# A change to a kernel

A Trainium2 kernel in raw Bass. Each change is traced through the code before it is run; then its result is given, and at the end why.

## The inputs

From the reference program:

~~~python
kernel_name = 'mk_seq_postln_d1_jaxref_r8_d602ba'
_drawn_inputs = setup_inputs
def setup_inputs(seed: int=0):
    np.random.seed(seed)
    _w = jnp.asarray
    def _L0_attn_setup():
        import jax, jax.numpy as jnp
        import numpy as np
        DIM = 128
        N_HEADS = 16
        B, T = (2, 256)
        key = jax.random.key(seed)
        ks = jax.random.split(key, 9)
        s = 1.0 / np.sqrt(DIM)
        return {'x': jax.random.normal(ks[0], (B, T, DIM), dtype=jnp.float32), 'Wq': jax.random.normal(ks[1], (DIM, DIM), dtype=jnp.float32) * s, 'bq': jnp.zeros((DIM,), dtype=jnp.float32), 'Wk': jax.random.normal(ks[2], (DIM, DIM), dtype=jnp.float32) * s, 'bk': jnp.zeros((DIM,), dtype=jnp.float32), 'Wv': jax.random.normal(ks[3], (DIM, DIM), dtype=jnp.float32) * s, 'bv': jnp.zeros((DIM,), dtype=jnp.float32), 'Wo': jax.random.normal(ks[4], (DIM, DIM), dtype=jnp.float32) * s, 'bo': jnp.zeros((DIM,), dtype=jnp.float32)}
    _L0_attn_in = _L0_attn_setup()
    def _L0_ffn_setup():
        import jax, jax.numpy as jnp
        import numpy as np
        B, S, D, E, F = (2, 128, 128, 14, 256)
        key = jax.random.key(seed)
        k0, k1, k2, k3 = jax.random.split(key, 4)
        h = jax.random.normal(k0, (B, S, D), jnp.float32)
        gate_w = jax.random.normal(k1, (E, D), jnp.float32) * 0.02
        w1 = jax.random.normal(k2, (E, D, F), jnp.float32) * (1.0 / np.sqrt(D).astype(np.float32))
        b1 = jnp.zeros((E, F), jnp.float32)
        w2 = jax.random.normal(k3, (E, F, D), jnp.float32) * (1.0 / np.sqrt(F).astype(np.float32))
        b2 = jnp.zeros((E, D), jnp.float32)
        return {'h': h, 'gate_w': gate_w, 'w1': w1, 'b1': b1, 'w2': w2, 'b2': b2}
    _L0_ffn_in = _L0_ffn_setup()
    _d = {'L0_attn_x': _L0_attn_in['x'], 'L0_attn_Wq': _L0_attn_in['Wq'], 'L0_attn_bq': _L0_attn_in['bq'], 'L0_attn_Wk': _L0_attn_in['Wk'], 'L0_attn_bk': _L0_attn_in['bk'], 'L0_attn_Wv': _L0_attn_in['Wv'], 'L0_attn_bv': _L0_attn_in['bv'], 'L0_attn_Wo': _L0_attn_in['Wo'], 'L0_attn_bo': _L0_attn_in['bo'], 'L0_ffn_gate_w': _L0_ffn_in['gate_w'], 'L0_ffn_w1': _L0_ffn_in['w1'], 'L0_ffn_b1': _L0_ffn_in['b1'], 'L0_ffn_w2': _L0_ffn_in['w2'], 'L0_ffn_b2': _L0_ffn_in['b2']}
    _x0 = _d['L0_attn_x']
    _d['L0_attn_x'] = jax.random.normal(jax.random.fold_in(jax.random.key(seed), 1), (8, 512, 128), dtype=_x0.dtype)
    del _x0
    return _d
def setup_inputs(seed=0):
    import zlib
    import numpy as np
    out = dict(_drawn_inputs(seed))
    spreads = {'L0_attn_bq': (0.0, 0.63),
     'L0_attn_bk': (0.0, 0.8),
     'L0_attn_bv': (0.0, 0.1),
     'L0_attn_bo': (0.0, 0.1),
     'L0_ffn_b1': (0.0, 0.348),
     'L0_ffn_b2': (0.0, 0.1)}
    factors = {}
    for name, (base, spread) in spreads.items():
        noise = np.random.default_rng([zlib.crc32(name.encode()), seed]).standard_normal(out[name].shape)
        drawn = base * np.exp(spread * noise) if base else spread * noise
        out[name] = jnp.asarray(drawn.astype(out[name].dtype))
    for name, factor in factors.items():
        out[name] = (out[name] * factor).astype(out[name].dtype)
    return out
~~~

## The kernel

This version passes the check below. Parts that the changes do not touch are left out, as marked.

~~~python
from contextlib import ExitStack
import concourse.bass as bass
from concourse import mybir
ALU = mybir.AluOpType
ACT = mybir.ActivationFunctionType
AX = mybir.AxisListType
F32 = mybir.dt.float32
F32R = mybir.dt.float32r
BF16 = mybir.dt.bfloat16
I32 = mybir.dt.int32
U32 = mybir.dt.uint32
def post_ln_attention_moe(nc, x, xT, WqT, bq, WkT, bk, WvT, bv, WoT, bo, gateT, w1, b1T, w2, b2, out):
    B, T, D = x.shape
    P = 128
    H = 16
    HD = D // H
    NQ = T // P
    NG = H // 4
    E, _, F = w1.shape
    FC = F // P
    NTOK = B * T
    TILES = NTOK // P
    TOPK = 2
    REG = NTOK + P
    ROW = D + 4
# ... lines 26 to 28 left out
    RING = 4
# ... lines 30 to 37 left out
    FULL = 32
# ... lines 39 to 44 left out
    NBANK = 10
    NUNIT = 5
    EB = NQ * E
    with ExitStack() as ctx:
# ... lines 49 to 63 left out
        DG = D + E
# ... lines 65 to 73 left out
        PER = NQ * TOPK * D
        side = sb("side", [P, 3 * PER])
        part = {n: side[:, T // 2 * at:T // 2 * (at + 1)].bitcast(BF16)
                for at, n in enumerate(("q_1", "q_2", "q_3", "k_1", "k_2", "k_3"))}
# ... lines 78 to 82 left out
        vst = sb("vst", [P, NQ, H, 48])
        nmax = sb("nmax", [P, NG, 16])
        nmrows = sb("nmrows", [P, 2, 32], BF16)
        probs = sb("probs", [P, 2, 2, 5 * T])
# ... lines 87 to 89 left out
        o_sb = sb("o_sb", [P, TB, 32])
# ... lines 91 to 100 left out
        x1s = [[sb(f"x1_{parity}_{choice}", [P, NQ, ROW]) for choice in ("first", "second")]
               for parity in ("even", "odd")]
        xr = sb("xr", [P, TILES * D])
# ... lines 104 to 110 left out
        rank = sb("rank", [P, NQ, E])
# ... lines 112 to 149 left out
        def fin_o(q):
            home = vst[:].rearrange("p i h w -> p (i h w)") if q < 3 else \
                side[:] if q < KNOWN else experts[:].rearrange("p e f -> p (e f)")
            at = (q % 3) * PER
# ... lines 154 to 164 left out
        psum = ctx.enter_context(nc.psum_tensor("psum", [P, 8, T], F32))
        ps_s = psum[:, 0:4, :].rearrange("p (s k) t -> p s k t", s=2)
        ps_t = psum[:, 4:6, :]
        ps_o = psum[:, 6, :]
        ps_m = psum[:, 7, :]
        S = {n: sem(n) for n in """
# ... lines 171 to 178 left out
            stats_ready aggr_ready vpe_ready rstd_ready moff_link moff_ready x1_ready x1_ids x1b_ready xr_copied
# ... lines 180 to 185 left out
        ITEMS = ("ot", "q", "k", "va", "vb", "on", "woa", "wob", "rk")
        filled = {n: sem(n + "_filled") for n in ITEMS if n not in ("ot", "on")}
        drained = {n: sem(n + "_drained") for n in ITEMS if n not in ("q", "k")}
        xs_loaded = [sem(f"xs_loaded_{r}") for r in range(STEP)]
        scattered = [sem(f"scattered_{parity}") for parity in ("even", "odd")]
        y_scattered = [sem(f"y_scattered_{r}") for r in range(STEP)]
# ... lines 192 to 234 stand in the diff
            return LINKS_POOL * min(b, KNOWN) + 2 * max(b - KNOWN, 0)
        def closing(b):
            return b == B - 1
        def last_group(b, c):
            return closing(b) and c == NG - 1
        def ahead(b, c, n):
            return b + (c + n) // NG, (c + n) % NG
        def owner(b, c, item):
# ... lines 243 to 262 stand in the diff
                body(b, b % 2)
        def multiply(eng, c):
            first = HD * (c - 1)
            eng.tensor_tensor(o_sb[:, :, first:first + 2 * HD].rearrange("p n (two d) -> p n two d", two=2),
                              ov[:].rearrange("p n (two w) -> p n two w", two=2)[:, :, :, 0:HD],
                              rz[:].unsqueeze(3).to_broadcast([P, TB, 2, HD]), ALU.mult).then_inc(S["o_ready"], 1)
        def lookup(engine, row, top, j):
            at = j if j < FULL else j - FULL
            _, found = nc.values_load_multi_w_load_instructions(
                tile_ei[j >= FULL][row:row + 1, at:at + LOOK], engines=(engine,), min_val=0, max_val=top,
# ... lines 273 to 283 left out
        def late(engine, j, n):
            first = j - lags(engine, j)[n]
# ... lines 286 to 306 left out
        def tile_live(j, count=NT):
            return 0 <= j < count
        def seg(g, j):
            h = g % 2
            at = {0: h * T, 1: 2 * T + h * T, 3: 2 * T + h * T + 3 * P, 2: 4 * T + h * 2 * P}[j]
            return at, T - P * j
        def pad_rows(eng, engine, first, end):
            eng.wait_ge(S["free_known"], 1)
            _, rows = nc.values_load_multi_w_load_instructions(
# ... lines 316 to 321 left out
        def _(sp):
# ... lines 323 to 350 left out
            def load_stacks(b, c, odd):
                if b == 0 and c == 0:
                    return
                if not (b == 0):
                    sp.wait_ge(S["st_filled"], (b - 1) * NBANK * NG + (c + 1) * NBANK)
# ... lines 356 to 363 left out
            def send_maxima(b, c):
                _, oc, n = owner(b, c, "m")
                sp.wait_ge(S["m_turned"], n + 1)
                if live(b):
                    sp.wait_ge(S["st_filled"], (b * NG + c) * NBANK + 1)
# ... lines 369 to 371 left out
            def store_part(b, name, n, odd):
# ... lines 373 to 378 left out
                first = 4 * HD if b == 0 else 0
                sp.dma_start(rows[first:P], part[f"{name}_{n}"][first:P, :].unsqueeze(1).to_broadcast(
                    [P - first, rows.shape[1], T])).then_inc(S[name + "_stored"], 16)
            def store_parts(b, name, odd):
                if name == "q" or not (b == 1):
                    for cc in range(NG):
                        taken = b if name == "q" else b - 1
                        if cc == 0:
                            taken = taken - 1
                        if not (taken == 0):
                            sp.wait_ge(qk_loaded[cc], taken * 48)
                for n in (1, 2, 3):
                    store_part(b, name, n, odd)
            def load_tiles(first, end):
                for j in range(first, end):
                    if (j - first) % LOOK == 0:
                        found = lookup(mybir.EngineType.SP, 1, DUMP, j)
                    if j >= STEP:
                        sp.wait_ge(y_scattered[j % STEP], 16 * (j // STEP))
                    sp.dma_start(xs[:, j % STEP, :], xs_dram[bass.ds(found[(j - first) % LOOK], P), :]
                                 ).then_inc(xs_loaded[j % STEP], 16)
            def body(b, odd):
                for c in range(NG):
                    nb, ncg = ahead(b, c, 3)
                    if live(nb):
# ... lines 404 to 406 left out
                    if live(owner(b, c, "m")[0]):
# ... lines 408 to 425 left out
                    if c == 1 and live(b) and live(b + 1):
                        sp.wait_ge(filled["vb"], b + 1)
                        sp.dma_start(xTv_sb[:], xT[bass.ds(b + 1, 1)].rearrange("b d t -> (b d) t")
                                     ).then_inc(S["xTv_loaded"], 16)
                    if c == 2 and live(b):
                        if not (b == 0):
                            sp.wait_ge(S["xbo_ready"], b)
                        sp.dma_start(xb[:, :, 0:D], x[bass.ds(b, 1)].rearrange("b (i p) d -> p (b i) d", p=P)
                                     ).then_inc(S["x_loaded"], 16)
                    if c == 0 and b == B:
                        sp.wait_ge(S["tables_ready"], 1)
                        for parity in range(2):
                            sp.wait_ge(scattered[parity], KNOWN // 2 * NQ * TOPK * 16)
                        load_tiles(0, STEP)
                    if c == 2 and live(b - 1):
                        sp.wait_ge(S["x1_ready"], b * NQ)
                        sp.dma_start(xr[:, bass.ds((b - 1) * T, T)].rearrange("p (i d) -> p i d", i=NQ),
                                     x1s[1 - odd][0][:, :, 0:D]).then_inc(S["xr_copied"], 16)
            for n in (1, 2, 3):
                store_part(0, "k", n, 0)
                store_part(0, "q", n, 0)
            batches(body)
            load_tiles(STEP, STEP + OUT_FIRST)
# ... lines 449 to 467 left out
            sp.wait_ge(S["pv_filled"], NG * B)
# ... lines 469 to 486 left out
        def _(pool):
# ... lines 488 to 545 left out
            def positions(b, odd):
                pool.wait_ge(drained["rk"], b + 1)
                link, n = S["place_link"], placed_by(b)
                pool.tensor_tensor(placed[:], hot[:], rank[:].unsqueeze(1).to_broadcast([P, TOPK, NQ, E]), ALU.mult
                                   ).then_inc(link, 1)
                pool.wait_ge(link, n + 1)
                pool.tensor_tensor(placed[:, :, :, 0:7], placed[:, :, :, 0:7], placed[:, :, :, 7:E], ALU.add
                                   ).then_inc(link, 1)
                pool.wait_ge(link, n + 2)
                pool.tensor_tensor(placed[:, :, :, 0:3], placed[:, :, :, 0:3], placed[:, :, :, 3:6], ALU.add
                                   ).then_inc(link, 1)
                pool.wait_ge(link, n + 3)
                pool.tensor_tensor(placed[:, :, :, 0:1], placed[:, :, :, 0:1], placed[:, :, :, 1:2], ALU.add
                                   ).then_inc(link, 1)
                pool.tensor_tensor(placed[:, :, :, 2:3], placed[:, :, :, 2:3], placed[:, :, :, 6:7], ALU.add
                                   ).then_inc(link, 1)
                pool.wait_ge(link, n + 5)
                pool.tensor_tensor(posf[:].unsqueeze(3), placed[:, :, :, 0:1], placed[:, :, :, 2:3], ALU.add
                                   ).then_inc(link, 1)
                pool.wait_ge(link, n + LINKS_POOL)
                if not (b < 2):
                    pool.wait_ge(scattered[odd], (b - odd) * (NQ * TOPK * 8))
# ... lines 568 to 584 stand in the diff
                                    (4, pr[:, 2 * T:4 * T].rearrange("p (n t) -> p n t", t=T)[:, :, 3 * P:4 * P]),
                                    (5, pr[:, 4 * T:5 * T].rearrange("p (n t) -> p n t", t=2 * P)[:, :, 0:P])):
                                pool.wait_ge(S["exp_done"], n + 5 * p + upto)
                                pool.affine_select(out=view, in_=view, compare_op=ALU.is_ge, fill=0.0, base=0,
                                                   pattern=[[0, view.shape[1]], [1, P]], channel_multiplier=-1
                                                   ).then_inc(S["masked"], 1)
                            send_rows(b, c, p, odd)
                            if closing(b) and (c, p) == (2, 0):
                                place_ids(b - 1, 1 - odd)
                            if closing(b) and (c, p) in LAST["early"]:
                                send(b - 1, 1 - odd, LAST["early"][c, p])
                            if c == 0 and p == 0 and live(b - 1):
# ... lines 597 to 608 left out
            def scale_output(b, c):
                pairs = (b * NG + c) // 2
                pool.wait_ge(S["rz_ready"], pairs + 1)
                if c == 1 and b > 0:
                    pool.wait_ge(drained["on"], b)
                multiply(pool, c)
            def add_bias(b):
                pool.wait_ge(S["x_loaded"], 16 * (b + 1))
                if not (b == 0):
                    pool.wait_ge(drained["wob"], b)
                else:
                    pool.wait_ge(S["bo_folded"], 1)
                pool.wait_ge(drained["vb"], b + 1)
                pool.tensor_tensor(xbo[:], xb[:], bo_bc[:].unsqueeze(1).to_broadcast([P, NQ, DG]),
                                   ALU.add).then_inc(S["xbo_ready"], 1)
            def place_ids(b, odd):
# ... lines 625 to 628 left out
                for k in range(TOPK):
                    pool.tensor_copy(x1s[odd][k][:, :, D:D + 1].bitcast(I32), slot[:, k, :].unsqueeze(2)
                                     ).then_inc(S["x1_ids"], 1)
                pool.wait_ge(S["x1_ids"], TOPK * (b + 1))
                pool.tensor_scalar(slot[:], slot[:], float(T * TOPK), None, ALU.add).then_inc(S["slot_ready"], 1)
            def send_rows(b, c, p, odd):
# ... lines 635 to 642 stand in the diff
                    pool.wait_ge(S["x1_ids"], TOPK * (b + 1))
                    pool.wait_ge(S["x1b_ready"], b + 1)
                for n in these:
                    k, i = n // NQ, n % NQ
                    pool.indirect_dma_start(
                        xs_dram, bass.IndirectOffsetOnAxis(pos[:, odd, k, i:i + 1], 0), x1s[odd][k][:, i, :], None,
                        bounds_check=DUMP - 1).then_inc(scattered[odd], 16)
            def put_out(first, end):
                for j in range(first, end):
# ... lines 652 to 658 left out
            def spread(n):
                these = SPREADS[n]
                at, count = these[0], len(these)
# ... lines 662 to 673 left out
        def _(act):
            def exp_bank(b, c, k):
                n = (b * NG + c) * NBANK + k
                act.wait_ge(S["st_filled"], n + 1)
                if k == 0 and not (b * NG + c < 2):
                    act.wait_ge(S["pv_first"], b * NG + c - 1)
                if k == 2 and not (b * NG + c < 2):
                    act.wait_ge(S["pv_filled"], b * NG + c - 1)
                p, kk = k // 5, k % 5
                act.activation(probs[:, c % 2, p, kk * T:(kk + 1) * T], ps_t[:, k % 2, :], ACT.Exp,
                               scale=SCALE).then_inc(S["exp_done"], 1)
# ... lines 685 to 695 left out
            def keep_values(b, item):
                first = 0 if item == "va" else 2
                halves = ps_m[:, 0:2 * DG].rearrange("p (i w) -> p i w", i=2)
                act.wait_ge(filled[item], b + 1)
# ... lines 700 to 703 left out
                if item == "va" and not (b == 0):
                    act.wait_ge(S["xbo_ready"], b)
                act.activation(xb[:, first:first + 2, D:DG], halves[:, :, D:DG], ACT.Copy
                               ).then_inc(drained[item], 1)
            def layernorm_rows(b, rows, odd):
                if not (b < 2):
                    act.wait_ge(scattered[odd], (b - odd) * (NQ * TOPK * 8))
                    act.wait_ge(S["xr_copied"], 16 * (b - 1))
                act.wait_ge(S["moff_ready"], b + 1)
                for i in rows:
                    act.activation(x1s[odd][0][:, i, 0:D], y[:, i, 0:D], ACT.Identity, bias=moff[:, i:i + 1],
                                   scale=rstd_of(b)[:, i:i + 1]).then_inc(S["x1_ready"], 1)
# ... lines 716 to 736 stand in the diff
                        if b == B and (c, k) == (0, 0):
                            act.wait_ge(S["iota_ready"], 7)
                            act.activation(hT_sb[:, 1, 0:1], tile_no[:], ACT.Gelu)
                        if b == B:
                            for j in TAIL["act"].get((c, k), ()):
# ... lines 742 to 757 left out
            def step(j):
# ... lines 759 to 764 left out
                if tile_live(j):
# ... lines 766 to 768 left out
                    for ch in range(FC):
                        last = act.activation(hT_sb[:, j % RING, P * ch:P * ch + P], psum[:, 2 + j % 2, P * ch:P * ch + P],
                                              ACT.Gelu, bias=expert(j)[:, B1_AT + ch:B1_AT + ch + 1])
                    last.then_inc(S["gelu_done"], 1)
# ... lines 773 to 787 left out
            def scale_rows(q, rows):
                for n in rows:
                    at = xr[:, q * T + P * n:q * T + P * n + P]
# ... lines 791 to 801 left out
        def _(pe):
            def columns(out, stationary, moving, **flags):
                for g in range(4):
                    last = pe.matmul(out[32 * g:32 * g + 32], stationary[:, 32 * g:32 * g + 32], moving,
                                     skip_group_check=True, **flags)
# ... lines 807 to 811 left out
            def score_unit(b, c, u):
# ... lines 813 to 823 left out
                for x in range(2):
                    bank = ps_s[:, (c + u) % 2, x, :]
                    for t, at in UNIT_PARTS[u]:
                        first, w = TWO * t + STRIP * x, TWO * t + STRIP * (x + 1)
# ... lines 828 to 831 left out
                    masked = TWO - STRIP * x
                    t, at = UNIT_PARTS[u][-1]
                    end = at + TWO * (t + 1)
# ... lines 835 to 840 left out
                    for g in range(4):
                        last = pe.matmul(diag_blocks[32 * g:32 * g + 32], bident[:, 0:STRIP],
                                         bmask[:, 0:len(UNIT_PARTS[u]), 0:masked], start=False, stop=True,
                                         skip_group_check=True)
                    last.then_inc(S["s_filled"], 1)
            def score_bank(b, c, k):
                n = (b * NG + c) * NBANK + k
                if k == 0:
                    pe.wait_ge(S["m_rows"], 32 * (b * NG + c + 1))
                if not (n < 2):
                    pe.wait_ge(S["exp_done"], n - 1)
                pair, kk = k // 5, k % 5
                for g in (2 * pair, 2 * pair + 1):
                    for j in range(NQ):
                        at, w = seg(g, j)
                        if at // T == kk:
                            last = columns(ps_t[:, k % 2, at % T:at % T + w],
                                           kst[:, c, g % 2, pair, P * j:P * j + P],
                                           qst[:, c, pair, P * j:T], start=True, stop=True)
                            if last_group(b, c):
# ... lines 861 to 886 stand in the diff
                    pe.wait_ge(S["wq_loaded" if name == "q" else "wk_loaded"], 16)
                pe.wait_ge(S["xT_loaded"], 16 * (b + 1))
                whole_or_columns(b, bank, (wq_sb if name == "q" else wk_sb)[:], xT_sb[:], True
                                 ).then_inc(filled[name], 1)
            def take_off(b, name, n, bank):
# ... lines 892 to 894 left out
                whole_or_columns(b, bank, nident[:], part[f"{name}_{n}"][:], False
                                 ).then_inc(S[name + "_left"], 1)
            def shared(b, c, k, item, odd):
                ob, oc, n = owner(b, c, item)
# ... lines 899 to 904 stand in the diff
                    pe.wait_ge(drained[prev[0]], prev[1])
                if item in ("q", "k"):
                    if item == "k" and b == 0:
                        pe.wait_ge(S["bo_folded"], 1)
                    project(ob, item, ps_m)
                    return
                halves = ps_m[:, 0:2 * DG].rearrange("p (i w) -> p i w", i=2)
                if item in ("va", "vb"):
                    if ob == 0 and item == "va":
                        pe.wait_ge(S["weights_loaded"], 16)
                    pe.wait_ge(S["xTv_loaded"], 16 * (ob + 1))
                    for n in range(2):
                        i = n if item == "va" else n + 2
                        last = columns(halves[:, n, :], xTv_sb[:, P * i:P * i + P], wv_sb[:], start=True, stop=True)
                if item in ("woa", "wob"):
                    if closing(ob) and item == "woa":
                        pe.wait_ge(S["tables_ready"], 1)
                    pe.wait_ge(drained["on"], ob + 1)
                    for n in range(2):
                        i = n if item == "woa" else n + 2
                        last = columns(halves[:, n, :], onT_sb[:, P * i:P * i + P], wo_sb[:], start=True, stop=True)
                if item == "rk":
                    if ob == 0:
                        pe.wait_ge(S["const_ready"], 4)
                    pe.wait_ge(S["hot_ready"], ob + 1)
                    columns(ps_m[:, 0:EB], tri[:], hotb[:].rearrange("p i e -> p (i e)"), start=True, stop=False)
                    for i in range(NQ):
                        behind = NQ - i
                        last = columns(ps_m[:, E * (i + 1):EB + E].rearrange("p (n e) -> p n e", e=E), ones[:],
                                       hotb[:, i:i + 1, :].to_broadcast([P, behind, E]), start=False,
                                       stop=(i == NQ - 1))
                last.then_inc(filled[item], 1)
            def body(b, odd):
                for c in range(NG):
                    sb_, sc_ = ahead(b, c, 2)
                    pb_, pc_ = ahead(b, c, -1)
                    if b == -1 and c == 2:
                        pe.wait_ge(S["st_zeroed"], 2)
                        pe.wait_ge(S["idents_ready"], 2)
# ... lines 944 to 950 stand in the diff
                        if live(b):
                            score_bank(b, c, k)
                        pv_at = PV_LAST if b == B else PV_AT
                        if k in pv_at and live(pb_):
                            pv(pb_, pc_, pv_at[k])
                        if (b, c) == (0, 2) and k in FOLD_AT:
                            fold(FOLD_AT[k])
                        if b == B:
                            for j in TAIL["pe"].get((c, k), ()):
# ... lines 960 to 970 stand in the diff
            def turn_table(n):
                if n == 0:
                    pe.wait_ge(drained["rk"], B - 1)
                    pe.wait_ge(S["first_link"], FIRST_STEPS)
                else:
                    pe.wait_ge(drained["rk"], B)
# ... lines 977 to 982 left out
            def fold(part):
                if part == 0:
                    pe.wait_ge(drained["vb"], 1)
# ... lines 986 to 988 left out
                if part == 1:
                    pe.wait_ge(S["w_turned_out"], 1)
                    pe.wait_ge(S["gate_centred"], 1)
                    for n in range(2):
                        last = pe.matmul(ps_m[:, E * n:E * n + E], turned_w[:, n, :], wv_sb[:, D:DG],
                                         start=True, stop=True)
                    last.then_inc(S["gate_folded"], 1)
# ... lines 996 to 1000 left out
            def step(j):
                first, second = late("pe", j, 0), late("pe", j, 1)
                if tile_live(j):
# ... lines 1004 to 1007 left out
                    else:
                        pe.wait_ge(S["s_reduced"], NUNIT * NG * B)
                        pe.wait_ge(S["experts_loaded"], 16 * 5)
                    pe.transpose(psum[:, j % 2, 0:P], xs[:, r, 0:D], ident[:]).then_inc(S["xsT_filled"], 1)
                if tile_live(first):
                    pe.wait_ge(S["xsT_copied"], first + 1)
                    pe.wait_ge(S["w_copied"], first + 1)
                    if first >= 2:
                        pe.wait_ge(S["gelu_done"], first - 1)
                    for ch in range(FC):
                        last = pe.matmul(psum[:, 2 + first % 2, P * ch:P * ch + P], expert(first)[:, P * ch:P * ch + P],
                                         xsT[:, first % RING, :], start=True, stop=True)
                    last.then_inc(S["h_filled"], 1)
                if tile_live(second):
# ... lines 1022 to 1032 left out
                    for ch in range(FC):
                        last = pe.matmul(y_bank(second), hT_sb[:, second % RING, P * ch:P * ch + P],
# ... lines 1035 to 1037 left out
            def warm_up():
                pe.wait_ge(S["scratch_src"], 4)
                for _ in range(5):
                    pe.matmul(ps_o, filler[:, 0, 0:P], filler[:, 0, 0:T], start=True, stop=True,
                              skip_group_check=True)
# ... lines 1043 to 1095 left out
        def _(dve):
# ... lines 1097 to 1152 left out
            def reduce_unit(b, c, u):
# ... lines 1154 to 1156 left out
                for t, at in UNIT_PARTS[u]:
                    last = dve.tensor_reduce(nmax[:, c, 2 * t:2 * t + 2], ps[:, :, at:at + TWO * (t + 1)], AX.X,
                                             ALU.max, negate=True)
                last.then_inc(S["s_reduced"], 1)
            def normalise(b, c, by_dve):
                pairs = (b * NG + c) // 2
                dve.wait_ge(S["pv_filled"], b * NG + c + 1)
                if not (pairs < 1):
                    dve.wait_ge(S["o_ready"], pairs)
                dve.transpose(ov[:].rearrange("p n w -> p (n w)"), ps_o).then_inc(drained["ot"], 1)
                dve.wait_ge(drained["ot"], pairs + 1)
                halves = ov[:].rearrange("p n (two w) -> p n two w", two=2)
                dve.reciprocal(rz[:].unsqueeze(3), halves[:, :, :, HD:HD + 1]).then_inc(S["rz_ready"], 1)
                if by_dve:
                    dve.wait_ge(S["rz_ready"], pairs + 1)
                    multiply(dve, c)
            def turn_rows(b):
                if not (b == 0):
                    dve.wait_ge(filled["wob"], b)
                dve.wait_ge(S["o_ready"], NG // 2 * (b + 1))
                dve.transpose(onT_sb[:], o_sb[:].rearrange("p n w -> p (n w)")).then_inc(drained["on"], 1)
# ... lines 1178 to 1201 left out
            def last_bias():
                dve.wait_ge(S["x_loaded"], 16 * B)
                dve.wait_ge(drained["wob"], B - 1)
                dve.wait_ge(drained["vb"], B)
                dve.tensor_tensor(xbo[:], xb[:], bo_bc[:].unsqueeze(1).to_broadcast([P, NQ, DG]),
                                  ALU.add).then_inc(S["xbo_ready"], 1)
            def statistics(b, rows):
                dve.wait_ge(drained["woa" if rows[0] == 0 else "wob"], b + 1)
                for i in rows:
                    dve.bn_stats(st[:, i, :], y[:, i, 0:D]).then_inc(S["stats_ready"], 1)
# ... lines 1212 to 1214 left out
                    dve.bn_aggr(mv[:, i, :], st[:, i, :]).then_inc(S["aggr_ready"], 1)
            def shared(b, c, item, odd):
# ... lines 1217 to 1222 stand in the diff
                    halves = ps_m[:, 0:2 * DG].rearrange("p (i w) -> p i w", i=2)
                    dve.wait_ge(filled[item], ob + 1)
                    if item == "woa":
                        dve.wait_ge(S["xbo_ready"], ob + 1)
                        if not (ob == 0):
                            dve.wait_ge(S["lg_link"], ob)
                    dve.tensor_tensor(y[:, first:first + 2, :], halves, xbo[:, first:first + 2, :], ALU.add
                                      ).then_inc(done, 1)
                if item == "rk":
                    dve.wait_ge(filled["rk"], ob + 1)
                    dve.wait_ge(S["top_link"], NTOP * (ob + 1))
                    dve.tensor_tensor(rank[:], ps_m[:, 0:EB].rearrange("p (i e) -> p i e", i=NQ),
                                      nxt[:].unsqueeze(1).to_broadcast([P, NQ, E]), ALU.add
                                      ).then_inc(S["rank_link"], 1)
                    dve.wait_ge(S["rank_link"], ob + 1)
                    dve.tensor_tensor(nxt[:], nxt[:], ps_m[:, EB:EB + E], ALU.add).then_inc(done, 1)
            def logits(b):
                dve.wait_ge(drained["wob"], b + 1)
# ... lines 1241 to 1246 left out
            def top_part(b, part):
                link = S["top_link"]
                if part == 0:
                    dve.wait_ge(drained["woa"], b + 1)
                    dve.wait_ge(drained["wob"], b + 1)
                    for i in range(NQ):
                        dve.max(best[:, b * NQ + i, :], y[:, i, D:DG]).then_inc(link, 1)
                if part == 1:
                    for i in range(NQ):
                        top_wait(b, i + 1)
                        dve.max_index(best_at[:, i, :], best[:, b * NQ + i, :], y[:, i, D:DG]).then_inc(link, 1)
                if part == 2:
                    top_wait(b, 2 * NQ)
                    if not (b == 0):
                        dve.wait_ge(S["place_link"], placed_by(b - 1) + 1)
                    dve.tensor_tensor(hot[:], column[:].unsqueeze(1).to_broadcast([P, TOPK, NQ, E]),
                                      best_at[:, :, 0:TOPK].rearrange("p i k -> p k i").unsqueeze(3).to_broadcast(
                                          [P, TOPK, NQ, E]), ALU.is_equal).then_inc(link, 1)
                if part == 3:
                    top_wait(b, NTOP)
                    dve.tensor_tensor(hotb[:], hot[:, 0], hot[:, 1], ALU.add).then_inc(S["hot_ready"], 1)
                if part == 4 and b == B - 1:
                    dve.wait_ge(S["lg_link"], B)
                    dve.tensor_tensor(top_v[:], best[:, :, 0:TOPK], rstd[:].unsqueeze(2).to_broadcast([P, TILES, TOPK]),
                                      ALU.mult).then_inc(link, 1)
                    top_wait(b, NTOP + 1)
                    every = lgm[:].rearrange("p (t e) -> p t e", e=E)
                    dve.tensor_tensor(every, every, top_v[:, :, 0:1].to_broadcast([P, TILES, E]),
                                      ALU.subtract).then_inc(link, 1)
                    dve.tensor_tensor(dm[:], top_v[:, :, 1], top_v[:, :, 0], ALU.subtract).then_inc(link, 1)
            def counts():
                return dve.tensor_tensor(tabs[:, 0, :], nxt[:], reg0[:], ALU.subtract)
            def tiles(table, last_part):
# ... lines 1280 to 1347 left out
            def step(j):
# ... lines 1349 to 1358 left out
                if tile_live(j):
# ... lines 1360 to 1363 left out
                    if j == WR // 2:
                        dve.wait_ge(S["st_filled"], NBANK * NG * B)
# ... lines 1366 to 1380 left out
            def rank_part(b, part, odd):
                link, n = S["place_link"], placed_by(b)
                if part == 0:
                    dve.wait_ge(S["pos_ready"], b)
                    dve.wait_ge(drained["rk"], b + 1)
# ... lines 1386 to 1395 left out
            def body(b, odd):
                for c in range(NG):
# ... lines 1398 to 1400 left out
                    sb_, sc_ = ahead(b, c, 2)
                    for k in range(NBANK):
                        if k in UNIT_AT and live(sb_):
                            reduce_unit(sb_, sc_, UNIT_AT[k])
                            if UNIT_AT[k] == NUNIT - 1:
                                split_maxima(sb_, sc_)
                        parity, ot_at, back = OT_LAST if b == B else OT_AT
                        if k == ot_at and live(ahead(b, c, back)[0]) and c % 2 == parity:
# ... lines 1409 to 1425 stand in the diff
                        if (c, k) == IDS_AT and b == B:
# ... lines 1427 to 1435 stand in the diff
                            for j in TAIL["dve"].get((c, k), ()):
# ... lines 1437 to 1443 stand in the diff
                            first_table(1)
                        if closing(b) and (c, k) == TABLE_AT[3]:
# ... lines 1446 to 1457 left out
            dve.wait_ge(S["xr_copied"], 16 * B)
            for q in range(B + 1):
# ... lines 1460 to 1464 left out
                if g >= 0:
# ... lines 1466 to 1468 left out
                    for n in range(NQ):
                        dve.bn_stats(fin_st[:, g % 2, n, :], xr[:, g * T + P * n:g * T + P * n + P]).then_inc(S["fin_moments"], 1)
# ... lines 1471 to 1519 left out
~~~

## The check

Each version is built for the chip and then run in the instruction-level simulator with its race detector on. The run must end, and the outputs must be finite and agree with the reference within bounds. A version can fail by a data race, a semaphore race, a deadlock, NaN or inf, wrong values, a read of memory that it has not written, or a refusal by the build. The simulator fills memory that was never written with NaN and refuses most reads of bytes that still belong to an earlier tile.

## Change 1, to the kernel above

~~~diff
--- before.py
+++ after.py
@@ -192,43 +192,52 @@
         o_loaded = [sem(f"o_loaded_{q}") for q in range(B)]
         out_stored = sem("out_stored")
         qk_loaded = [sem(f"qk_loaded_{c}") for c in range(NG)]
-        MISC = {
-            (0, 2): "q", (0, 9): "va",
-            (1, 1): "vb", (1, 3): "woa", (1, 5): "wob",
-            (2, 4): "rk", (3, 2): "k"}
-        PART_STEP = 2
+        PART_STEP = 3
         UNIT_AT = {1: 0, 3: 1, 5: 2, 7: 3, 9: 4}
         STRIP = 32
         TWO = 2 * STRIP
         UNIT_PARTS = ([(7, 0)], [(6, 0), (0, 7 * TWO)], [(5, 0), (1, 6 * TWO)], [(4, 0), (2, 5 * TWO)], [(3, 0)])
-        PV_AT = {4: (0,), 8: (1, 3, 2)}
-        PV_LAST = {6: (0,), 9: (1, 3, 2)}
+        PIECES = {"0a": (0, 0, T // 2), "0b": (0, T // 2, T), "1": (1, P, T), "3": (3, 3 * P, T), "2": (2, 2 * P, T)}
+        PV_AT = {3: ("0a",), 5: ("0b",), 7: ("1",), 9: ("3", "2")}
+        PV_LAST = {6: ("0a", "0b"), 9: ("1", "3", "2")}
         PV_MASKS = {0: 4, 1: 4, 3: 5, 2: 6}
         PV_EXPS = {0: 7, 1: 9, 3: 9, 2: 10}
-        OT_AT = (0, 8, -1)
-        ON_AT = (1, 1)
+        OT_AT = (1, 0, -2)
         OT_LAST = (1, 0, -2)
         FOLD_AT = {0: 0, 3: 1, 6: 2}
-        SHARED_AT = {(1, 4): "woa", (1, 6): "wob", (2, 5): "rk"}
-        STATS_AT = {(1, 5): (0, 1), (1, 7): (2, 3)}
-        AGGR_AT = (1, 8)
+        STEADY = {
+            "misc": {(0, 1): "q", (0, 9): "va", (1, 1): "vb", (1, 3): "rk_late", (1, 6): "woa", (1, 8): "wob", (2, 1): "k"},
+            "on": (1, 3),
+            "shared": {(1, 4): "rk_late", (1, 6): "woa", (1, 8): "wob"},
+            "stats": {(1, 7): (0, 1), (1, 9): (2, 3)}, "aggr": (2, 0),
+            "top": {(2, 6): (0,), (3, 4): (1,)}, "top_late": {(0, 2): (2,), (0, 6): (3,)},
+            "ln": {(3, 0): (0, 1), (3, 2): (2, 3)}, "copy": (3, 6), "rank": None}
+        OPENING = dict(STEADY, misc={(0, 1): "q", (0, 9): "va", (1, 1): "vb", (3, 1): "k"})
+        CLOSING = {
+            "misc": {(0, 9): "va", (1, 1): "vb", (1, 3): "rk_late", (1, 6): "woa", (1, 8): "wob", (2, 9): "rk"},
+            "on": (1, 3),
+            "shared": {(1, 4): "rk_late", (1, 7): "woa", (1, 9): "wob", (3, 0): "rk"},
+            "stats": {(1, 8): (0, 1), (2, 0): (2, 3)}, "aggr": (2, 1),
+            "top": {(2, 1): (0,), (2, 3): (1,), (2, 4): (2,), (2, 5): (3,)}, "top_late": {(0, 2): (2,), (0, 6): (3,)},
+            "ln": {(2, 6): (0, 1), (2, 8): (2, 3)}, "copy": (3, 0), "rank": (3, 0)}
+        ENDING = {
+            "misc": {(1, 3): "woa", (1, 5): "wob", (2, 4): "rk"},
+            "on": None,
+            "shared": {(1, 4): "woa", (1, 6): "wob", (2, 5): "rk"},
+            "stats": {(1, 5): (0, 1), (1, 7): (2, 3)}, "aggr": (1, 8),
+            "top": {(1, 8): (0,), (2, 0): (1,), (2, 1): (2,), (2, 2): (3,), (3, 4): (4,)}, "top_late": {},
+            "ln": {(2, 6): (0, 1), (2, 8): (2, 3)}, "copy": (3, 1), "rank": (2, 6)}
         LOGITS_AT = (2, 2)
-        RANK_AT = (2, 6)
-        LN_AT = {(2, 6): (0, 1), (2, 8): (2, 3)}
-        TOP_AT = {(1, 8): (0,), (2, 0): (1,), (2, 1): (2,), (2, 2): (3,), (3, 4): (4,)}
         NTOP = 2 * NQ + 1
         LINKS_POOL = 6
         LAST = {
-            "ln": {(2, 4): (0, 1), (2, 6): (2, 3)},
-            "copy": (2, 8),
-            "scatter": {(0, 0): (2,), (0, 1): (3, 4), (1, 0): (5, 6), (1, 1): (7,)},
+            "scatter": {(1, 1): (0, 1), (2, 0): (2, 3, 4, 5), (2, 1): (6, 7)},
             "early": {(2, 1): range(TOPK * NQ)}}
         TABLE_AT = ((2, 0), (3, 0), (3, 7), (3, 8))
         BIAS_AT = (0, 3)
         IDS_AT = (0, 4)
         OFFSET_AT = (2, 1)
-        SCATTER_NEXT = {(3, 1): (0, 1)}
-        SCATTER_AT = {(0, 0): (2,), (0, 1): (3,), (1, 0): (4,), (1, 1): (5,), (2, 0): (6,), (2, 1): (7,)}
+        SCATTER_AT = {(1, 1): (0,), (2, 0): (1, 2), (2, 1): (3,), (3, 0): (4, 5), (3, 1): (6, 7)}
         def live(b):
             return 0 <= b < B
         def placed_by(b):
@@ -243,20 +252,17 @@
             if item == "m":
                 bb, cc = ahead(b, c, 1)
                 return bb, cc, bb * NG + cc
-            bb = b + {"q": 1, "k": 2, "va": 0, "vb": 0}.get(item, -1)
+            bb = b + {"q": 1, "k": 2, "va": 0, "vb": 0, "rk_late": -2}.get(item, -1)
             return bb, None, bb
-        ORDER = sorted(MISC)
+        def plan(b):
+            return OPENING if b < 1 else ENDING if b == B else CLOSING if closing(b) else STEADY
+        PRODUCTS = [(bb, at, plan(bb)["misc"][at]) for bb in range(-1, B + 1) for at in sorted(plan(bb)["misc"])]
         def before(b, c, k):
-            n = ORDER.index((c, k))
-            bb = b
-            for _ in range(3 * len(ORDER)):
-                n -= 1
-                if n < 0:
-                    n, bb = len(ORDER) - 1, bb - 1
-                item = MISC[ORDER[n]]
-                ob, _, count = owner(bb, ORDER[n][0], item)
+            n = PRODUCTS.index((b, (c, k), plan(b)["misc"][c, k]))
+            for bb, at, item in reversed(PRODUCTS[:n]):
+                ob, _, count = owner(bb, at[0], item)
                 if live(ob):
-                    return item, count + 1
+                    return item.removesuffix("_late"), count + 1
             return None
         def batches(body):
             for b in range(-1, B + 1):
@@ -568,17 +574,17 @@
                 pool.tensor_copy(pos[:, odd, :, :], posf[:]).then_inc(S["pos_ready"], 1)
             def body(b, odd):
                 for c in range(NG):
-                    if c == 3 and live(b) and live(b - 1) and not closing(b):
-                        positions(b - 1, 1 - odd)
                     if live(b):
                         n = (b * NG + c) * NBANK
                         for p in range(2):
-                            if p == 1 and c == 0 and live(b - 1):
+                            if p == 0 and c == 1 and live(b - 1):
                                 scale_output(b - 1, 3)
-                            if p == 1 and c == 2 and not closing(b):
+                            if p == 0 and c == 3 and not closing(b):
                                 scale_output(b, 1)
-                            if c == 1 and p == 1 and live(b - 1):
+                            if c == 2 and p == (0 if closing(b) else 1) and live(b - 1):
                                 reciprocal_spread(b - 1)
+                            if c == 1 and p == 1 and live(b - 2) and b < B:
+                                positions(b - 2, odd)
                             pr = probs[:, c % 2, p, :]
                             for upto, view in () if last_group(b, c) else (
                                     (4, pr[:, 0:4 * T].rearrange("p (n t) -> p n t", t=T)[:, :, 0:P]),
@@ -635,8 +641,6 @@
                 at = LAST["scatter"] if closing(b) else SCATTER_AT
                 if (c, p) in at and live(b - 2):
                     send(b - 2, odd, at[c, p])
-                if (c, p) in SCATTER_NEXT and live(b - 1) and not closing(b):
-                    send(b - 1, 1 - odd, SCATTER_NEXT[c, p])
             def send(b, odd, these):
                 if 0 in these:
                     pool.wait_ge(S["pos_ready"], b + 1)
@@ -716,21 +720,22 @@
             def body(b, odd):
                 for c in range(NG):
                     for k in range(NBANK):
-                        item = MISC.get((c, k - 1) if k else (c - 1, NBANK - 1))
+                        misc = plan(b)["misc"]
+                        item = misc.get((c, k - 1) if k else (c - 1, NBANK - 1))
                         if item in ("va", "vb") and live(owner(b, c, item)[0]):
                             keep_values(owner(b, c, item)[0], item)
                         for name in ("q", "k"):
                             for n in (1, 2, 3):
-                                if MISC.get((c, k - 1 - PART_STEP * (n - 1))) == name:
+                                if misc.get((c, k - 1 - PART_STEP * (n - 1))) == name:
                                     ob = owner(b, c, name)[0]
                                     if live(ob) and not (ob == 0):
                                         take_part(ob, name, n, ps_m)
                         if live(b):
                             exp_bank(b, c, k)
-                        ln_at = LAST["ln"] if closing(b) else LN_AT
+                        ln_at = plan(b)["ln"]
                         if (c, k) in ln_at and live(b - 1):
                             layernorm_rows(b - 1, ln_at[c, k], 1 - odd)
-                        if (c, k) == (LAST["copy"] if closing(b) else (3, 1)) and live(b - 1):
+                        if (c, k) == plan(b)["copy"] and live(b - 1):
                             act.wait_ge(S["x1_ready"], NQ * b)
                             act.activation(x1s[1 - odd][1][:, :, 0:D], x1s[1 - odd][0][:, :, 0:D], ACT.Copy
                                            ).then_inc(S["x1b_ready"], 1)
@@ -861,26 +866,28 @@
                                 last = columns(ps_t[:, k % 2, at % T:at % T + P], bmask[:, 0, :], bident[:],
                                                start=False, stop=True)
                 last.then_inc(S["st_filled"], 1)
-            def pv(b, c, tiles):
+            def pv(b, c, pieces):
                 n = b * NG + c
                 if last_group(b, c):
-                    pe.wait_ge(S["exp_done"], NBANK * n + max(PV_EXPS[j] for j in tiles))
+                    pe.wait_ge(S["exp_done"], NBANK * n + max(PV_EXPS[PIECES[piece][0]] for piece in pieces))
                 else:
-                    pe.wait_ge(S["masked"], 6 * n + max(PV_MASKS[j] for j in tiles))
-                if 0 in tiles:
+                    pe.wait_ge(S["masked"], 6 * n + max(PV_MASKS[PIECES[piece][0]] for piece in pieces))
+                if "0a" in pieces:
                     pe.wait_ge(drained["vb"], b + 1)
                     if c % 2 == 0 and n >= 2:
                         pe.wait_ge(drained["ot"], n // 2)
-                for j in tiles:
+                for piece in pieces:
+                    j, first, end = PIECES[piece]
                     for g in range(4):
-                        at, w = seg(g, j)
+                        at = seg(g, j)[0] - P * j
                         own = 16 - 16 * (c % 2)
-                        last = pe.matmul(ps_o[32 * g:32 * g + 32, P * j:T], vst[:, j, 4 * c + g, own:own + 32],
-                                         probs[:, c % 2, g // 2, at:at + w], start=(j == 0 and c % 2 == 0),
-                                         stop=(j == 2 and c % 2 == 1), skip_group_check=True)
-                    if j == 0:
+                        last = pe.matmul(ps_o[32 * g:32 * g + 32, first:end], vst[:, j, 4 * c + g, own:own + 32],
+                                         probs[:, c % 2, g // 2, at + first:at + end],
+                                         start=(piece == "0a" and c % 2 == 0), stop=(piece == "2" and c % 2 == 1),
+                                         skip_group_check=True)
+                    if piece == "0b":
                         last.then_inc(S["pv_first"], 1)
-                if 2 in tiles:
+                if "2" in pieces:
                     last.then_inc(S["pv_filled"], 1)
             def project(b, name, bank):
                 if b == 0:
@@ -899,6 +906,7 @@
                 if not live(ob) or (item in ("q", "k") and ob == 0):
                     return
                 prev = before(b, c, k)
+                item = item.removesuffix("_late")
                 if prev is not None and prev[0] in ("q", "k"):
                     pe.wait_ge(S[prev[0] + "_parts"], 3 * prev[1])
                 elif prev is not None:
@@ -944,7 +952,7 @@
                         pe.wait_ge(S["masks_ready"], 8)
                     waiting = (b, c) == (-1, 3)
                     if waiting:
-                        shared(b, c, 2, "k", odd)
+                        shared(b, c, 1, "k", odd)
                     for k in range(NBANK):
                         if k in UNIT_AT and live(sb_):
                             score_unit(sb_, sc_, UNIT_AT[k])
@@ -960,11 +968,12 @@
                                 step(j)
                         if closing(b) and (c, k) == TABLE_AT[2]:
                             turn_table(0)
-                        if (c, k) in MISC and not (waiting and MISC[c, k] == "k"):
-                            shared(b, c, k, MISC[c, k], odd)
+                        misc = plan(b)["misc"]
+                        if (c, k) in misc and not (waiting and misc[c, k] == "k"):
+                            shared(b, c, k, misc[c, k], odd)
                         for name in ("q", "k"):
                             for n in (1, 2):
-                                if MISC.get((c, k - PART_STEP * n)) == name:
+                                if misc.get((c, k - PART_STEP * n)) == name:
                                     ob = owner(b, c, name)[0]
                                     if live(ob) and not (ob == 0):
                                         take_off(ob, name, n, ps_m)
@@ -1217,6 +1226,7 @@
                 ob, oc, n = owner(b, c, item)
                 if not live(ob):
                     return
+                item = item.removesuffix("_late")
                 done = drained[item]
                 if item in ("woa", "wob"):
                     first = 0 if item == "woa" else 2
@@ -1409,17 +1419,17 @@
                             normalise(*ahead(b, c, back), b == B or closing(b) and c > 0)
                             if b == B:
                                 turn_rows(b - 1)
-                        if (c, k) == ON_AT and live(b) and live(b - 1):
+                        if (c, k) == plan(b)["on"] and live(b - 1):
                             turn_rows(b - 1)
                         if (b, c) == (0, 2) and k - 1 in FOLD_AT:
                             fold(FOLD_AT[k - 1])
-                        if (c, k) in SHARED_AT:
-                            shared(b, c, SHARED_AT[c, k], odd)
-                        if (c, k) in STATS_AT and live(b - 1):
-                            statistics(b - 1, STATS_AT[c, k])
-                        if (c, k) == AGGR_AT and live(b - 1):
+                        if (c, k) in plan(b)["shared"]:
+                            shared(b, c, plan(b)["shared"][c, k], odd)
+                        if (c, k) in plan(b)["stats"] and live(b - 1):
+                            statistics(b - 1, plan(b)["stats"][c, k])
+                        if (c, k) == plan(b)["aggr"] and live(b - 1):
                             aggregates(b - 1)
-                        if (c, k) == AGGR_AT and b == B:
+                        if (c, k) == plan(b)["aggr"] and b == B:
                             last_variance()
                         if (c, k) == OFFSET_AT and b == B:
                             last_offset()
@@ -1427,9 +1437,12 @@
                             last_ids()
                         if (c, k) == LOGITS_AT and b == B:
                             logits(b - 1)
-                        if (c, k) in TOP_AT and live(b - 1):
-                            for part in TOP_AT[c, k]:
+                        if (c, k) in plan(b)["top"] and live(b - 1):
+                            for part in plan(b)["top"][c, k]:
                                 top_part(b - 1, part)
+                        if (c, k) in plan(b)["top_late"] and live(b - 2):
+                            for part in plan(b)["top_late"][c, k]:
+                                top_part(b - 2, part)
                         if b == B and (c, k) == BIAS_AT:
                             last_bias()
                         if b == B:
@@ -1437,7 +1450,7 @@
                                 step(j)
                         if closing(b) and (c, k) == TABLE_AT[0]:
                             first_table(0)
-                        if (c, k) == RANK_AT and live(b - 1) and b >= B - 1:
+                        if (c, k) == plan(b)["rank"] and live(b - 1):
                             for n in range(3):
                                 rank_part(b - 1, n, 1 - odd)
                         if closing(b) and (c, k) == TABLE_AT[1]:
~~~

### Trace

1. Hunks in order.
 - Constants: `MISC` becomes per-batch plans `STEADY`, `OPENING`, `CLOSING`, `ENDING`; `PART_STEP` 2 to 3; `PIECES` splits pv tile 0 into "0a" and "0b" (PSUM bank 6, `ps_o`); `OT_AT` `(0, 8, -1)` to `(1, 0, -2)`; scatter tables change.
 - `owner`, `before`: new item `rk_late` (batch b-2); `PRODUCTS` is an explicit list of products on bank 7 (`ps_m`).
 - Pool `body`: `positions(b - 2, odd)` at c=1, p=1; `scale_output` moves from p=1 of c=0/2 to p=0 of c=1/3; `reciprocal_spread` moves.
 - `send_rows`: the `SCATTER_NEXT` branch goes.
 - ACT `body`: tables come from `plan(b)`.
 - `pv`: works in pieces; `pv_first` after "0b".
 - PE `shared` and `body`: `_late` is stripped, plan lookup, opening "k" at k=1.
 - DVE `shared` and `body`: `_late` is stripped, plan lookups, `top_late`, rank from the plan.

2. Sizes: x is (8, 512, 128), so B=8, T=512, NQ=4, NG=4, H=16, HD=8. There are no new buffers, so no space sum is needed.

3. Do the pv pieces address the same data? Old tile 1 used `at:at + w`. Now `at = seg(g, j)[0] - P * j`, sliced `at + first:at + end`; for j=1, g=0, at=1024-128 and the slice is 1024:1408, as before. j=3 gives 1408:1536. For j=0 the halves are 0:256 and 256:512.
 `start=(piece == "0a" and c % 2 == 0)`: the Trainium skill's PSUM page states that `first_mm` clears the bits of the whole bank on the written quadrants. "0b", without it, then finds clear bits in columns 256:512 and overwrites. Each g writes only its own quadrant. Odd c accumulates. This closes.

4. Can "0a" overwrite `ps_o` before it is read? For even n it waits `drained["ot"] >= n // 2`. At n=2 it is issued in group 3 at k=3; DVE normalises group 3-2=1 at (c=3, k=0) and raises the count to 1. The later pair, n=4, is issued at (1,1) k=3, and DVE at (1,1) k=0 normalises (0,3), giving 2. DVE's wait `pv_filled` for group n-1 is met by PE at k=9 of group n. No cycle appears here.

5. `before`: at b=-1 the product "k" at (3,1) looks back; vb and va have owner -1, and q has owner 0, so it gives ("q", 1) and waits `q_parts >= 3`. A middle trip, b=3: k at (2,1) looks back to wob of batch 2, and `drained["wob"] >= 3`. Closing, b=7: rk_late (batch 5) has vb as predecessor, and woa waits `drained["rk"] >= 6`; rk (batch 6) follows wob. ENDING's first live product is woa of batch 7, whose predecessor is rk of batch 6. Each strips `_late`. It closes.

6. Parts: `PART_STEP=3` with q at k=1 gives ACT takes at k=2, 5, 8 and PE take-offs at k=4, 7. The next product, va at k=9, waits three parts. k at (2,1) follows the same pattern with nothing until the next batch's q. Fine.

7. Top and rank order on DVE: in loop b, parts 2 and 3 of batch b-2 run at (0,2) and (0,6), then parts 0 and 1 of batch b-1 at (2,6) and (3,4). The `top_link` increments stay batch by batch: 4+4+1=9=`NTOP`. In closing, batch 5 finishes at c=0 before batch 6 begins at (2,1). `hot` of the next batch waits `placed_by(b - 1) + 1`, which is the op that reads `hot` and `rank`. This closes.

8. Is y safe with LN moved to (3,0) and (3,2)? The next DVE write of y at (1,6) waits `filled["woa"]`; PE reaches that after `drained["va"]` and `drained["vb"]`, which ACT raises after the LN rows in its queue, and DVE raises rk_late's between. Ordered through the printed waits.

9. Scatter: `positions(b - 2, odd)` stands before `send_rows` at (1,1), and `send` waits `pos_ready >= b - 1`. The x1 rows that LN rewrites in loop b belong to batch b-3, whose last sends were in loop b-1. Fine.

10. Do Pool and DVE still split the output scaling once per pair? DVE: `normalise(*ahead(b, c, back), b == B or closing(b) and c > 0)`. The second argument tests the loop's own c. Under the old `(0, 8, -1)`, closing visited c=0 (group (6,3), `by_dve` False) and c=2 (group (7,1), True). Under the new `(1, 0, -2)`, the visits are c=1 and c=3.
 - b=3, c=1: group (2,3), `by_dve` False; Pool runs `scale_output(2, 3)`. c=3: group (3,1), False; Pool runs `scale_output(3, 1)`. One each.
 - b=7, c=3: group (7,1), True; Pool is excluded by `not closing(b)`. One.
 - b=7, c=1: group (6,3), and `closing(b) and c > 0` is now True, so DVE calls `multiply(dve, 3)`. Pool's condition `p == 0 and c == 1 and live(b - 1)` has no closing test, so it calls `scale_output(6, 3)` as well. Two.
 - b=8, c=1: group (7,3), True; Pool's block needs `live(8)`, False. One.

11. Is the double multiply at closing ordered? pairs = (6*4+3)//2 = 13. Pool waits `rz_ready >= 14`. DVE raises `rz_ready` to 14, waits for 14, and multiplies. Both write `o_sb[:, :, 16:32]` from `ov` and `rz`. Neither waits for the other's `o_ready`: Pool's other wait is `drained["on"]`, taken only if c == 1, and here c == 3. The engines are independent, so the two writes have no order between them. The values are equal, but the bytes are the same and nothing orders the accesses.

12. The consequences continue. `turn_rows(6)` at (1,3) waits `o_ready >= NG // 2 * 7 = 14`. Thirteen earlier pairs plus either of the two new increments meets it, so DVE can transpose `o_sb` into `onT_sb` while Pool still writes. Likewise the next `normalise` (pairs=14) waits `o_ready >= 14` before it rewrites `ov`, which Pool may still read. The same ambiguity is a semaphore fault too, but the unordered pair of writes comes first, before any wait for 14 can choose between them.

13. Does anything stop the run earlier than closing? Steps 4 to 9 show no cycle in loops -1 to 6. Several waits of `send`, `place_ids` and `store_part` are left out, so a fault there is not excluded, only not shown. In closing, Pool reaches `scale_output(6, 3)` because DVE's `rz_ready` needs `pv_filled` of (6,3), whose masks Pool finished in loop 6.

14. Forecast: the certain fault is that the pair (6,3) is scaled by both Pool and DVE into the same columns of `o_sb`, without an order. The ambiguous `o_ready` wait ranks behind it, since it follows the writes. A data race is expected.

Verdict before the run: it fails with a data race (chance of passing: 4 in 100).

### Result

The version failed with a data race.

~~~text
RaceCondition: Single-core race (core 0)
WRITE(o_sb) without proper synchronization with prior op WRITE(o_sb) which is DVE instruction #505, but this WRITE is only synchronized with DVE instructions through #504.
Prior Instruction I-13838 : DVE TensorTensor wait:S[rz_ready]>=14 out=[dt.float32@o_sb_set+16:[[512, 128], [32, 16], [1, 16]]] in=[dt.float32@ov_set:[[512, 128], [16, 32], [1, 8]], dt.float32@rz_set:[[32, 128], [1, 32], [0, 8]]] op=AluOpType.mult  update:S[o_ready]++1
Current Instruction I-2182 :  PL TensorTensor wait:S[rz_ready]>=14 out=[dt.float32@o_sb_set+16:[[512, 128], [32, 16], [1, 16]]] in=[dt.float32@ov_set:[[512, 128], [16, 32], [1, 8]], dt.float32@rz_set:[[32, 128], [1, 32], [0, 8]]] op=AluOpType.mult  update:S[o_ready]++1
~~~

## Trying a fix

Step 10 found this: both instructions wait `rz_ready` 14 and write `o_sb` from offset 16, the pair (6,3). The closing test `c > 0` must select only the visit at c=3, group (7,1), which Pool skips, leaving (6,3) to Pool as in earlier loops.

~~~diff
--- before.py
+++ after.py
@@ -1417,5 +1417,5 @@
                         parity, ot_at, back = OT_LAST if b == B else OT_AT
                         if k == ot_at and live(ahead(b, c, back)[0]) and c % 2 == parity:
-                            normalise(*ahead(b, c, back), b == B or closing(b) and c > 0)
+                            normalise(*ahead(b, c, back), b == B or closing(b) and c > 1)
                             if b == B:
                                 turn_rows(b - 1)
~~~

In the closing loop Pool alone scales (6,3) and DVE alone scales (7,1), so `o_ready` gains one count per pair and reaches 16 after (7,3). The wait for 14 in `turn_rows(6)` then means Pool's write, which Pool reaches without needing a later DVE step. No space changes. The remaining risk is a second fault in the moved rank, scatter or normalisation work, where some waits stand in left-out lines; the printed ones close. Chance of passing: 69 in 100.

The patched version passed the check.

The run confirms that, with each pair scaled by one engine, the check passes; a chip did not run the patched version. The patch cures the fault and gives up no part of the change. The try's "must select only the visit at c=3" is too strong: adding `not closing(b)` to Pool's test for `scale_output(b - 1, 3)` would also leave one writer. Step 10 found the two writers; the wait for 14 and the columns from 16, which the try credits to it, stand in step 11. The hunk was the whole patch, so this run tested it alone.

## Why change 1 failed

The rule, from code and message: two engines' writes to the same bytes must be ordered by waits, directly or through other instructions, or one of the two has to go. Before the change, `(0, 8, -1)` visited the group at c=0, where `c > 0` was false, so Pool alone scaled it.

A chip is exposed too (not run). The two products are equal as long as Pool reads `ov` and `rz` before DVE rewrites them, but `o_ready` gains a surplus: 15 after (6,3), 16 after (7,1). `turn_rows(7)` waits for 16, so its wait can pass before DVE's own multiply of (7,3), issued just ahead of it, has finished. The Trainium skill's VectorE page says that such a same-engine read-after-write without an effective wait can read stale data.

The trace in hindsight. Steps 10 and 11 decided it, and both hold: the unchanged test was evaluated at the moved visit, and the count and columns were worked out before the run. Step 12's ambiguous `o_ready` is real by the code, and the patched version lacks it, since each pair is multiplied once there; the step stopped at 14 and missed the surplus that meets `turn_rows(7)` early. Step 13 is wrong to name `send` among the functions with left-out waits: with the diff, all its lines are printed, and it waits for `pos_ready`, `x1_ids` and `x1b_ready`. The doubts on `place_ids` and `store_part`, whose lines are partly left out, were fair; the patched version ran to the end in the simulator, so they did not stop it there.

To carry over. When a change moves the slot at which a step runs, re-evaluate every unchanged condition that reads the slot's loop index, and count, for the special batches, how many engines take each unit of work.
